# A change to a kernel

A Trainium2 kernel in Tile for eight cores. Each change is traced through the code before it is run; then its result is given, and at the end why.

## The inputs

From the reference program:

~~~python
kernel_name = 'mk_xattn_ffn_d1_seqx_r4_ec5ece'
~~~

The reference program's inputs, by name, type and shape, before any split over the cores:

~~~text
x: bfloat16 [8, 512, 256]
ctx_1024: bfloat16 [8, 1601, 256]
L0_xattn_Wq: bfloat16 [256, 256]
L0_xattn_bq: bfloat16 [256]
L0_xattn_Wk: bfloat16 [256, 256]
L0_xattn_bk: bfloat16 [256]
L0_xattn_Wv: bfloat16 [256, 256]
L0_xattn_bv: bfloat16 [256]
L0_xattn_Wo: bfloat16 [256, 256]
L0_xattn_bo: bfloat16 [256]
L0_ffn_w_gate: bfloat16 [704, 256]
L0_ffn_w_up: bfloat16 [704, 256]
L0_ffn_w_down: bfloat16 [256, 704]
~~~

## The kernel

This version passes the check below. Lines that stand in the diff are not repeated here, as marked.

~~~python
# ... lines 1 to 3 stand in the diff
F32 = mybir.dt.float32
BF = mybir.dt.bfloat16
I32 = mybir.dt.int32
ALU = mybir.AluOpType
ACTF = mybir.ActivationFunctionType
AX = mybir.AxisListType
ALL = ("core_a", "core_b", "hbm")
B, S, D, SK, H, HD, FI = 8, 512, 256, 1601, 16, 16, 704
NT = 13
HORD = (0, 2, 4, 6, 1, 3, 5, 7)
GROUPS = [list(range(8))]
BIG = float(2**22)
SHRINK = 1.0 + 2.0**-20
def input_shard_spec():
    return {
        "x": (ALL, None, None),
        "ctx_1024": (ALL, None, None),
        "L0_ffn_w_gate": (ALL, None),
        "L0_ffn_w_up": (ALL, None),
        "L0_ffn_w_down": (ALL, None),
# ... lines 24 to 171 stand in the diff
        with tc.collective(replica_groups=GROUPS, shared_outs=[wall[:]], sems=1) as cc:
            inc = cc.remote_dma_broadcast_einops(wall[:], wq_s[:], remote_sem=cc.sems[0], repeat="R p f -> S p R f")
            cc.wait_inc(cc.sems[0], inc, acquire=[wall[:]])
        wd = dp.tile([3, 8, 128, 176], BF, name="wd")
# ... lines 176 to 339 stand in the diff
~~~

## The check

Each version is built for the chip and then run in the instruction-level simulator with its race detector on. The run must end, and the outputs must be finite and agree with the reference within bounds. A version can fail by a data race, a semaphore race, a deadlock, NaN or inf, wrong values, a read of memory that it has not written, or a refusal by the build. The simulator fills memory that was never written with NaN and refuses most reads of bytes that still belong to an earlier tile. Tile gives a tile its slot at its first write; tiles of one tag take their slots in the order in which the code first writes them, while other ready work may be reordered; a deadlock over slots is found when the kernel is built.

## Change 1, to the kernel above

~~~diff
--- before.py
+++ after.py
@@ -1,3 +1,4 @@
+from contextlib import ExitStack
 import concourse.bass as bass
 from concourse import mybir
 from concourse.masks import make_identity
@@ -24,148 +25,191 @@
     }
 def kernel(tc, ins, outs):
     nc = tc.nc
+    ET = mybir.EngineType
+    with tc.sbuf_pool(name="const", bufs=1) as cp, tc.sbuf_pool(
+        name="work", bufs=2
+    ) as wp, tc.sbuf_pool(name="pt", bufs=5) as ptp, tc.psum_pool(
+        name="psM", bufs=1
+    ) as psM, tc.tile_pool(
+        name="dr", bufs=1, space=bass.MemoryType.DRAM
+    ) as dp:
+        with tc.manual_schedule(engines={ET.PE, ET.Activation, ET.DVE, ET.Pool}):
+            _kernel(tc, nc, ins, outs, cp, wp, ptp, psM, dp)
+def _kernel(tc, nc, ins, outs, cp, wp, ptp, psM, dp):
     x_d, ctx_d, out_d = ins["x"], ins["ctx_1024"], outs[0]
     V, A, G, T = nc.vector, nc.scalar, nc.gpsimd, nc.tensor
-    with tc.sbuf_pool(name="const", bufs=1) as cp, tc.sbuf_pool(
-        name="work", bufs=2
-    ) as wp, tc.sbuf_pool(name="pt", bufs=6) as ptp, tc.psum_pool(
-        name="psS", bufs=2
-    ) as psS, tc.psum_pool(name="psM", bufs=1) as psM, tc.tile_pool(
-        name="dr", bufs=1, space=bass.MemoryType.DRAM
-    ) as dp:
-        xs = cp.tile([128, 4, D], BF, name="xs")
-        nc.sync.dma_start(out=xs[:], in_=x_d[0].rearrange("(t p) d -> p t d", p=128))
-        wnat = {}
-        for i, k in enumerate(("Wq", "Wk", "Wv", "Wo")):
-            w = cp.tile([128, 2, D], BF, name="n" + k)
-            A.dma_start(out=w[:], in_=ins["L0_xattn_" + k][:, :].rearrange("(b p) d -> p b d", p=128))
-            wnat[k] = w
-        cx = cp.tile([128, 12, D], BF, name="cx")
-        cxl = cp.tile([65, D], BF, name="cxl")
-        csrc = ctx_d[0, 0:1536].rearrange("(p t) d -> p t d", t=12)
-        for i in range(3):
-            nc.sync.dma_start(out=cx[:, 4 * i : 4 * i + 4], in_=csrc[:, 4 * i : 4 * i + 4])
-        nc.sync.dma_start(out=cxl[:], in_=ctx_d[0, 1536:1601])
-        bcol = cp.tile([128, 4, 2], BF, name="bcol")
-        for i, k in enumerate(("bq", "bk", "bv")):
-            A.dma_start(out=bcol[:, i], in_=ins["L0_xattn_" + k][:].rearrange("(b p) -> p b", p=128), allow_slow_non_contiguous=True)
-        bo_b = cp.tile([128, D], BF, name="bo_b")
-        A.dma_start(out=bo_b[:], in_=ins["L0_xattn_bo"][:].unsqueeze(0).to_broadcast([128, D]))
-        wsh = cp.tile([128, 3, 11, 16], BF, name="wsh")
-        for i, k in enumerate(("w_gate", "w_up", "w_down")):
-            A.dma_start(
-                out=wsh[:, i],
-                in_=ins["L0_ffn_" + k][:, :].flatten().rearrange("(p n c) -> p n c", p=128, c=16),
+    xs = cp.tile([128, 4, D], BF, name="xs")
+    xsrc = x_d[0].rearrange("(t p) d -> p t d", p=128)
+    wnat = {k: cp.tile([128, 2, D], BF, name="n" + k) for k in ("Wq", "Wk", "Wv", "Wo")}
+    cx = cp.tile([128, 12, D], BF, name="cx")
+    cxl = cp.tile([65, D], BF, name="cxl")
+    csrc = ctx_d[0, 0:1536].rearrange("(p t) d -> p t d", t=12)
+    bcol = cp.tile([128, 4, 2], BF, name="bcol")
+    bo_b = cp.tile([128, D], BF, name="bo_b")
+    wsh = cp.tile([128, 3, 11, 16], BF, name="wsh")
+    def wload(eng, k):
+        eng.dma_start(out=wnat[k][:], in_=ins["L0_xattn_" + k][:, :].rearrange("(b p) d -> p b d", p=128))
+    def bload(i, k):
+        nc.sync.dma_start(
+            out=bcol[:, i], in_=ins["L0_xattn_" + k][:].rearrange("(b p) -> p b", p=128), allow_slow_non_contiguous=True
+        )
+    nc.sync.dma_start(out=xs[:, 0:2], in_=xsrc[:, 0:2])
+    wload(A, "Wq")
+    nc.sync.dma_start(out=cx[:, 0:4], in_=csrc[:, 0:4])
+    wload(A, "Wk")
+    bload(0, "bq")
+    bload(1, "bk")
+    wload(nc.sync, "Wv")
+    nc.sync.dma_start(out=cx[:, 4:8], in_=csrc[:, 4:8])
+    nc.sync.dma_start(out=cx[:, 8:12], in_=csrc[:, 8:12])
+    nc.sync.dma_start(out=cxl[:], in_=ctx_d[0, 1536:1601])
+    nc.sync.dma_start(out=xs[:, 2:4], in_=xsrc[:, 2:4])
+    for i, k in enumerate(("w_gate", "w_up", "w_down")):
+        nc.sync.dma_start(
+            out=wsh[:, i], in_=ins["L0_ffn_" + k][:, :].flatten().rearrange("(p n c) -> p n c", p=128, c=16)
+        )
+    wload(nc.sync, "Wo")
+    bload(2, "bv")
+    nc.sync.dma_start(out=bo_b[:], in_=ins["L0_xattn_bo"][:].unsqueeze(0).to_broadcast([128, D]))
+    warm = cp.tile([128, 1], F32, name="warm")
+    mhalf = cp.tile([128, 4], F32, name="mhalf")
+    G.memset(mhalf[:], -0.5)
+    A.activation(out=warm[:], in_=mhalf[:, 0:1], func=ACTF.Exp)
+    ident = cp.tile([128, 128], BF, name="ident")
+    make_identity(nc, ident[:])
+    pi = cp.tile([128, 1], I32, name="pi")
+    G.iota(pi[:], pattern=[[0, 1]], base=0, channel_multiplier=1)
+    vaug = cp.tile([128, NT, H, HD + 1], BF, name="vaug")
+    G.memset(vaug[:, :, :, HD : HD + 1], 1.0)
+    V.tensor_scalar(out=pi[:], in0=pi[:], scalar1=16, scalar2=4, op0=ALU.bitwise_and, op1=ALU.logical_shift_right)
+    msk = cp.tile([128, 2], F32, name="msk")
+    V.tensor_copy(out=msk[:, 1:2], in_=pi[:])
+    V.tensor_scalar(out=msk[:, 0:1], in0=msk[:, 1:2], scalar1=-1.0, scalar2=1.0, op0=ALU.mult, op1=ALU.add)
+    bcf = cp.tile([128, 2, 2], F32, name="bcf")
+    bqm = cp.tile([128, 2, 2], F32, name="bqm")
+    def rstd(mv, n):
+        ve = wp.tile([128, 2], F32, name="ve", tag="ve")
+        r = wp.tile([128, 2], F32, name="rs", tag="rs")
+        G.tensor_scalar(out=ve[:, :n], in0=mv[:, :n, 1], scalar1=1e-5, scalar2=1.0, op0=ALU.add, op1=ALU.mult)
+        G.tensor_tensor(out=r[:, :n], in0=ve[:, :n], in1=mhalf[:, :n], op=ALU.pow)
+        return r
+    xn = cp.tile([128, 4, D], BF, name="xn")
+    def ln1(t0):
+        st = wp.tile([128, 2, 6], F32, name="st", tag="st")
+        mv = wp.tile([128, 2, 2], F32, name="mv", tag="mv")
+        for t in range(2):
+            V.bn_stats(out=st[:, t], in_=xs[:, t0 + t])
+        for t in range(2):
+            V.bn_aggr(out=mv[:, t], in_=st[:, t])
+        r1 = rstd(mv, 2)
+        yield
+        for t in range(2):
+            V.tensor_scalar(
+                out=xn[:, t0 + t], in0=xs[:, t0 + t], scalar1=mv[:, t, 0:1], scalar2=r1[:, t : t + 1], op0=ALU.subtract, op1=ALU.mult
             )
-        ident = cp.tile([128, 128], BF, name="ident")
-        make_identity(nc, ident[:])
-        pi = cp.tile([128, 1], I32, name="pi")
-        G.iota(pi[:], pattern=[[0, 1]], base=0, channel_multiplier=1)
-        V.tensor_scalar(out=pi[:], in0=pi[:], scalar1=16, scalar2=4, op0=ALU.bitwise_and, op1=ALU.logical_shift_right)
-        msk = cp.tile([128, 2], F32, name="msk")
-        V.tensor_copy(out=msk[:, 1:2], in_=pi[:])
-        V.tensor_scalar(out=msk[:, 0:1], in0=msk[:, 1:2], scalar1=-1.0, scalar2=1.0, op0=ALU.mult, op1=ALU.add)
-        bcf = cp.tile([128, 3, 2], F32, name="bcf")
-        V.tensor_copy(out=bcf[:], in_=bcol[:, 0:3])
-        mhalf = cp.tile([128, 4], F32, name="mhalf")
-        G.memset(mhalf[:], -0.5)
-        vaug = cp.tile([128, NT, H, HD + 1], BF, name="vaug")
-        G.memset(vaug[:], 1.0)
-        def rstd(mv, n):
-            ve = wp.tile([128, 4], F32, name="ve", tag="ve")
-            r = wp.tile([128, 4], F32, name="rs", tag="rs")
-            G.tensor_scalar(out=ve[:, :n], in0=mv[:, :n, 1], scalar1=1e-5, scalar2=1.0, op0=ALU.add, op1=ALU.mult)
-            G.tensor_tensor(out=r[:, :n], in0=ve[:, :n], in1=mhalf[:, :n], op=ALU.pow)
-            return r
-        st = wp.tile([128, 4, 6], F32, name="st", tag="st")
-        mv = wp.tile([128, 4, 2], F32, name="mv", tag="mv")
-        for t in range(4):
-            V.bn_stats(out=st[:, t], in_=xs[:, t])
-            V.bn_aggr(out=mv[:, t], in_=st[:, t])
-        r1 = rstd(mv, 4)
-        xn = cp.tile([128, 4, D], BF, name="xn")
-        for t in range(4):
-            V.tensor_scalar(out=xn[:, t], in0=xs[:, t], scalar1=mv[:, t, 0:1], scalar2=r1[:, t : t + 1], op0=ALU.subtract, op1=ALU.mult)
-        wT = {}
-        def wtrans(k):
-            ps = psS.tile([128, 2, 256], BF, name="wtp", tag="S")
-            w = cp.tile([128, 2, D], BF, name="T" + k)
-            for ki in range(2):
-                for ob in range(2):
-                    T.transpose(out=ps[:, ki, ob * 128 : ob * 128 + 128], in_=wnat[k][:, ob, ki * 128 : ki * 128 + 128], identity=ident[:])
-            V.tensor_copy(out=w[:], in_=ps[:])
-            wT[k] = w
-        wtrans("Wq")
-        xnT = cp.tile([128, 2, S], BF, name="xnT")
-        ps = psS.tile([128, 2, S], BF, name="xtp", tag="S")
-        for ki in range(2):
-            for t in range(4):
-                T.transpose(out=ps[:, ki, t * 128 : t * 128 + 128], in_=xn[:, t, ki * 128 : ki * 128 + 128], identity=ident[:])
-        V.tensor_copy(out=xnT[:], in_=ps[:])
-        qz = cp.tile([128, 2, 2, S], BF, name="qz")
-        ps = psS.tile([128, 2, S], F32, name="qps", tag="S")
-        for b in range(2):
-            for ki in range(2):
-                T.matmul(ps[:, b], lhsT=wT["Wq"][:, ki, b * 128 : b * 128 + 128], rhs=xnT[:, ki], start=ki == 0, stop=ki == 1)
-            for par in range(2):
-                V.tensor_scalar(out=qz[:, b, par], in0=ps[:, b], scalar1=bcf[:, 0, b : b + 1], scalar2=msk[:, par : par + 1], op0=ALU.add, op1=ALU.mult)
-        wtrans("Wk")
-        wtrans("Wv")
-        cT = cp.tile([128, 2, SK], BF, name="cT")
-        kT = cp.tile([128, 2, SK], BF, name="kT")
-        def ctx_chunk(c):
-            n = 512 if c < 3 else 65
-            o = c * 512
-            ps = psS.tile([128, 2, 512], BF, name="ctp", tag="S")
+    def act_copy(out, in_):
+        A.activation(out=out, in_=in_, func=ACTF.Copy)
+    def dve_copy(out, in_):
+        V.tensor_copy(out=out, in_=in_)
+    wT = {k: cp.tile([128, 2, D], BF, name="T" + k) for k in wnat}
+    xnT = cp.tile([128, 2, S], BF, name="xnT")
+    qz = cp.tile([128, 2, 2, S], BF, name="qz")
+    cT = cp.tile([128, 2, SK], BF, name="cT")
+    kT = cp.tile([128, 2, SK], BF, name="kT")
+    def m_tile(shape, dt, name):
+        return psM.tile(shape, dt, name=name, tag="m")
+    def wtrans(k, pt, copy):
+        ps = pt([128, 2, 256], BF, "wtp")
+        for ki in range(2):
+            for ob in range(2):
+                T.transpose(out=ps[:, ki, ob * 128 : ob * 128 + 128], in_=wnat[k][:, ob, ki * 128 : ki * 128 + 128], identity=ident[:])
+        copy(wT[k][:], ps[:])
+    def xtrans(t0, pt, copy):
+        ps = pt([128, 2, 256], BF, "xtp")
+        for ki in range(2):
+            for t in range(2):
+                T.transpose(out=ps[:, ki, t * 128 : t * 128 + 128], in_=xn[:, t0 + t, ki * 128 : ki * 128 + 128], identity=ident[:])
+        copy(xnT[:, :, t0 * 128 : t0 * 128 + 256], ps[:])
+    def qproj(b, q0, pt, split):
+        ps = pt([128, 256], F32, "qps")
+        for ki in range(2):
+            T.matmul(ps[:], lhsT=wT["Wq"][:, ki, b * 128 : b * 128 + 128], rhs=xnT[:, ki, q0 : q0 + 256], start=ki == 0, stop=ki == 1)
+        V.tensor_scalar(out=qz[:, b, 0, q0 : q0 + 256], in0=ps[:], scalar1=bcf[:, 0, b : b + 1], scalar2=msk[:, 0:1], op0=ALU.add, op1=ALU.mult)
+        if split:
+            A.activation(out=qz[:, b, 1, q0 : q0 + 256], in_=ps[:], func=ACTF.Identity, scale=msk[:, 1:2], bias=bqm[:, b, 1:2])
+        else:
+            V.tensor_scalar(out=qz[:, b, 1, q0 : q0 + 256], in0=ps[:], scalar1=bcf[:, 0, b : b + 1], scalar2=msk[:, 1:2], op0=ALU.add, op1=ALU.mult)
+    def ctrans(c, pt, copies):
+        n = 512 if c < 3 else 65
+        o = c * 512
+        ps = pt([128, 2, 512], BF, "ctp")
+        for ki in range(2):
             for j in range(4 if c < 3 else 1):
                 src = cx[:, 4 * c + j] if c < 3 else cxl[:]
                 m = 128 if c < 3 else 65
-                for ki in range(2):
-                    T.transpose(out=ps[:, ki, j * 128 : j * 128 + m], in_=src[:, ki * 128 : ki * 128 + 128], identity=ident[:m, :m])
-            V.tensor_copy(out=cT[:, :, o : o + n], in_=ps[:, :, :n])
-            ps = psS.tile([128, 2, 512], F32, name="kps", tag="S")
-            for b in range(2):
-                for ki in range(2):
-                    T.matmul(ps[:, b, :n], lhsT=wT["Wk"][:, ki, b * 128 : b * 128 + 128], rhs=cT[:, ki, o : o + n], start=ki == 0, stop=ki == 1)
-                V.tensor_scalar(out=kT[:, b, o : o + n], in0=ps[:, b, :n], scalar1=bcf[:, 1, b : b + 1], scalar2=None, op0=ALU.add)
-            for j in range(0, 4 if c < 3 else 1, 2):
-                ps = psS.tile([128, 2, H, HD], F32, name="vps", tag="S")
-                nj = 2 if c < 3 else 1
-                m = 128 if c < 3 else 65
-                for jj in range(nj):
-                    kk = o + (j + jj) * 128
-                    for ki in range(2):
-                        T.matmul(ps[:m, jj], lhsT=cT[:, ki, kk : kk + m], rhs=wT["Wv"][:, ki], start=ki == 0, stop=ki == 1)
-                t0 = 4 * c + j
-                V.tensor_copy(out=vaug[:m, t0 : t0 + nj, :, :HD], in_=ps[:m, :nj])
-        for c in range(4):
-            ctx_chunk(c)
-        wtrans("Wo")
-        ps = psM.tile([128, D], F32, name="crow", tag="m")
-        for ki in range(2):
-            T.matmul(ps[:], lhsT=bcol[:, 2, ki : ki + 1].to_broadcast([128, 128]), rhs=wT["Wo"][:, ki], start=ki == 0, stop=ki == 1)
-        crow = cp.tile([128, D], F32, name="crow_sb")
-        V.tensor_tensor(out=crow[:], in0=ps[:], in1=bo_b[:], op=ALU.add)
-        xr = cp.tile([128, 4, D], F32, name="xr")
-        for t in range(4):
-            G.tensor_tensor(out=xr[:, t], in0=xs[:, t], in1=crow[:], op=ALU.add)
-        def quant(src, dst, nb, floor, tag):
-            P = 128
-            am = wp.tile([P, nb], F32, name="am", tag="am" + tag)
-            sc = wp.tile([P, nb], F32, name="sc", tag="sc" + tag)
-            rs = wp.tile([P, nb], F32, name="rq", tag="rq" + tag)
-            t = wp.tile([P, nb, 16], F32, name="qt", tag="qt" + tag)
-            M = wp.tile([P, nb, 16], F32, name="qM", tag="qM" + tag)
-            V.tensor_reduce(out=am[:], in_=src, axis=AX.X, op=ALU.max, apply_absolute_value=True)
-            V.tensor_scalar(out=sc[:], in0=am[:], scalar1=1.0 / 6.0, scalar2=floor, op0=ALU.mult, op1=ALU.max)
-            V.tensor_scalar(out=rs[:], in0=sc[:], scalar1=SHRINK, scalar2=None, op0=ALU.mult)
-            V.reciprocal(out=rs[:], in_=rs[:])
-            V.tensor_tensor(out=t[:], in0=src, in1=rs[:].unsqueeze(2).to_broadcast([P, nb, 16]), op=ALU.mult)
-            V.tensor_scalar(out=M[:].bitcast(I32), in0=t[:].bitcast(I32), scalar1=0x7FFFFFFF, scalar2=None, op0=ALU.bitwise_and)
-            V.tensor_scalar(out=M[:], in0=M[:], scalar1=1.0, scalar2=BIG, op0=ALU.max, op1=ALU.mult)
-            V.tensor_tensor(out=t[:], in0=t[:], in1=M[:], op=ALU.add)
-            V.tensor_tensor(out=t[:], in0=t[:], in1=M[:], op=ALU.subtract)
-            V.tensor_tensor(out=dst, in0=t[:], in1=sc[:].unsqueeze(2).to_broadcast([P, nb, 16]), op=ALU.mult)
+                T.transpose(out=ps[:, ki, j * 128 : j * 128 + m], in_=src[:, ki * 128 : ki * 128 + 128], identity=ident[:m, :m])
+        if len(copies) == 1:
+            copies[0](cT[:, :, o : o + n], ps[:, :, :n])
+        else:
+            for ki in range(2):
+                copies[ki](cT[:, ki, o : o + n], ps[:, ki, :n])
+    def kproj(c, b, pt, act):
+        n = 512 if c < 3 else 65
+        o = c * 512
+        ps = pt([128, 512], F32, "kps")
+        for ki in range(2):
+            T.matmul(ps[:, :n], lhsT=wT["Wk"][:, ki, b * 128 : b * 128 + 128], rhs=cT[:, ki, o : o + n], start=ki == 0, stop=ki == 1)
+        if act:
+            A.activation(out=kT[:, b, o : o + n], in_=ps[:, :n], func=ACTF.Identity, bias=bcf[:, 1, b : b + 1])
+        else:
+            V.tensor_scalar(out=kT[:, b, o : o + n], in0=ps[:, :n], scalar1=bcf[:, 1, b : b + 1], scalar2=None, op0=ALU.add)
+    def vproj(t0, pt, copy):
+        nj, m = (2, 128) if t0 < 12 else (1, 65)
+        ps = pt([128, 2, H, HD], F32, "vps")
+        for j in range(nj):
+            kk = (t0 + j) * 128
+            for ki in range(2):
+                T.matmul(ps[:m, j], lhsT=cT[:, ki, kk : kk + m], rhs=wT["Wv"][:, ki], start=ki == 0, stop=ki == 1)
+        copy(vaug[:m, t0 : t0 + nj, :, :HD], ps[:m, :nj])
+    with tc.psum_pool(name="psP", bufs=6) as psP:
+        def p_tile(shape, dt, name):
+            return psP.tile(shape, dt, name=name, tag="p")
+        ln = ln1(0)
+        next(ln)
+        wtrans("Wq", p_tile, act_copy)
+        wtrans("Wk", p_tile, act_copy)
+        ctrans(0, p_tile, (act_copy, dve_copy))
+        for _ in ln:
+            pass
+        xtrans(0, p_tile, dve_copy)
+        V.tensor_copy(out=bcf[:], in_=bcol[:, 0:2])
+        V.tensor_tensor(out=bqm[:], in0=bcf[:, 0].unsqueeze(2).to_broadcast([128, 2, 2]), in1=msk[:].unsqueeze(1).to_broadcast([128, 2, 2]), op=ALU.mult)
+        kproj(0, 0, p_tile, True)
+        wtrans("Wv", p_tile, act_copy)
+        qproj(0, 0, p_tile, True)
+    def quant(src, dst, nb, floor, tag, last=False):
+        P = 128
+        am = wp.tile([P, nb], F32, name="am", tag="am" + tag)
+        sc = wp.tile([P, nb], F32, name="sc", tag="sc" + tag)
+        rs = wp.tile([P, nb], F32, name="rq", tag="rq" + tag)
+        t = wp.tile([P, nb, 16], F32, name="qt", tag="qt" + tag)
+        M = wp.tile([P, nb, 16], F32, name="qM", tag="qM" + tag)
+        V.tensor_reduce(out=am[:], in_=src, axis=AX.X, op=ALU.max, apply_absolute_value=True)
+        V.tensor_scalar(out=sc[:], in0=am[:], scalar1=1.0 / 6.0, scalar2=floor, op0=ALU.mult, op1=ALU.max)
+        V.tensor_scalar(out=rs[:], in0=sc[:], scalar1=SHRINK, scalar2=None, op0=ALU.mult)
+        V.reciprocal(out=rs[:], in_=rs[:])
+        V.tensor_tensor(out=t[:], in0=src, in1=rs[:].unsqueeze(2).to_broadcast([P, nb, 16]), op=ALU.mult)
+        V.tensor_scalar(out=M[:].bitcast(I32), in0=t[:].bitcast(I32), scalar1=0x7FFFFFFF, scalar2=None, op0=ALU.bitwise_and)
+        V.tensor_scalar(out=M[:], in0=M[:], scalar1=1.0, scalar2=BIG, op0=ALU.max, op1=ALU.mult)
+        E = V if last else G
+        E.tensor_tensor(out=t[:], in0=t[:], in1=M[:], op=ALU.add)
+        E.tensor_tensor(out=t[:], in0=t[:], in1=M[:], op=ALU.subtract)
+        E.tensor_tensor(out=dst, in0=t[:], in1=sc[:].unsqueeze(2).to_broadcast([P, nb, 16]), op=ALU.mult)
+    gT = cp.tile([128, 2, 2, FI], BF, name="gT")
+    dT = cp.tile([128, 6, D], BF, name="dT")
+    gn = [cp.tile([128, 6, D], BF, name="gn%d" % k) for k in range(2)]
+    dn = cp.tile([128, 2, FI], BF, name="dn")
+    def weights_gather():
         wq_s = cp.tile([128, 528], BF, name="wq_s")
         quant(wsh[:].rearrange("p k n c -> p (k n) c"), wq_s[:].rearrange("p (n c) -> p n c", c=16), 33, 1e-12, "w")
         wall = cp.tile([128, 8, 528], BF, name="wall")
@@ -176,164 +220,270 @@
         for k in range(3):
             nc.sync.dma_start(out=wd[k].rearrange("r p f -> p r f"), in_=wall[:, :, k * 176 : k * 176 + 176])
         wfl = wd[:].rearrange("k r p f -> k (r p f)")
-        gT = cp.tile([128, 2, 2, FI], BF, name="gT")
-        dT = cp.tile([128, 6, D], BF, name="dT")
         for k in range(2):
-            gn = cp.tile([128, 6, D], BF, name="gn%d" % k)
             gsrc = wfl[k].rearrange("(o d) -> o d", d=D)
-            nc.sync.dma_start(out=gn[:, 0:5], in_=gsrc[0:640].rearrange("(t p) d -> p t d", p=128))
-            nc.sync.dma_start(out=gn[0:64, 5], in_=gsrc[640:704])
+            nc.sync.dma_start(out=gn[k][:, 0:5], in_=gsrc[0:640].rearrange("(t p) d -> p t d", p=128))
+            nc.sync.dma_start(out=gn[k][0:64, 5], in_=gsrc[640:704])
+        nc.sync.dma_start(out=dn[:], in_=wfl[2].rearrange("(b p i) -> p b i", b=2, p=128))
+    def gtrans(k, ki):
+        ps = m_tile([128, 768], BF, "gtp")
+        for t in range(6):
+            m = 128 if t < 5 else 64
+            T.transpose(out=ps[:, t * 128 : t * 128 + m], in_=gn[k][:m, t, ki * 128 : ki * 128 + 128], identity=ident[:m, :m])
+        V.tensor_copy(out=gT[:, ki, k], in_=ps[:, :FI])
+    def dtrans(hh):
+        ps = m_tile([128, 3, D], BF, "dtp")
+        for t in range(3):
+            m = 128 if hh * 3 + t < 5 else 64
+            for b in range(2):
+                T.transpose(out=ps[:m, t, b * 128 : b * 128 + 128], in_=dn[:, b, (hh * 3 + t) * 128 : (hh * 3 + t) * 128 + m], identity=ident[:])
+        if hh == 0:
+            V.tensor_copy(out=dT[:, 0:3], in_=ps[:])
+        else:
+            V.tensor_copy(out=dT[:, 3:5], in_=ps[:, 0:2])
+            V.tensor_copy(out=dT[:64, 5], in_=ps[:64, 2])
+    crow = cp.tile([128, D], F32, name="crow_sb")
+    xr = cp.tile([128, 4, D], F32, name="xr")
+    def const_row():
+        ps = m_tile([128, D], F32, "crow")
+        for ki in range(2):
+            T.matmul(ps[:], lhsT=bcol[:, 2, ki : ki + 1].to_broadcast([128, 128]), rhs=wT["Wo"][:, ki], start=ki == 0, stop=ki == 1)
+        V.tensor_tensor(out=crow[:], in0=ps[:], in1=bo_b[:], op=ALU.add)
+        for t in range(4):
+            G.tensor_tensor(out=xr[:, t], in0=xs[:, t], in1=crow[:], op=ALU.add)
+    def rest():
+        mt, dc = m_tile, dve_copy
+        vproj(0, mt, dc)
+        yield
+        vproj(2, mt, dc)
+        yield
+        for c in (1, 2, 3):
+            ctrans(c, mt, (dc,))
+            yield
+            kproj(c, 0, mt, False)
+            yield
+            vproj(4 * c, mt, dc)
+            yield
+            if c < 3:
+                vproj(4 * c + 2, mt, dc)
+                yield
+        qproj(1, 0, mt, False)
+        yield
+        for c in range(4):
+            kproj(c, 1, mt, False)
+            yield
+        weights_gather()
+        yield
+        yield
+        ln = ln1(2)
+        next(ln)
+        yield
+        yield
+        for _ in ln:
+            pass
+        xtrans(2, mt, dc)
+        yield
+        qproj(0, 256, mt, False)
+        yield
+        qproj(1, 256, mt, False)
+        yield
+        wtrans("Wo", mt, dc)
+        yield
+        const_row()
+        yield
+        for k in range(2):
             for ki in range(2):
-                ps = psM.tile([128, 768], BF, name="gtp", tag="m")
-                for t in range(6):
-                    m = 128 if t < 5 else 64
-                    T.transpose(out=ps[:, t * 128 : t * 128 + m], in_=gn[:m, t, ki * 128 : ki * 128 + 128], identity=ident[:m, :m])
-                V.tensor_copy(out=gT[:, ki, k], in_=ps[:, :FI])
-        dn = cp.tile([128, 2, FI], BF, name="dn")
-        nc.sync.dma_start(out=dn[:], in_=wfl[2].rearrange("(b p i) -> p b i", b=2, p=128))
+                gtrans(k, ki)
+                yield
         for hh in range(2):
-            ps = psM.tile([128, 3, D], BF, name="dtp", tag="m")
-            for t in range(3):
-                m = 128 if hh * 3 + t < 5 else 64
-                for b in range(2):
-                    T.transpose(out=ps[:m, t, b * 128 : b * 128 + 128], in_=dn[:, b, (hh * 3 + t) * 128 : (hh * 3 + t) * 128 + m], identity=ident[:])
-            if hh == 0:
-                V.tensor_copy(out=dT[:, 0:3], in_=ps[:])
-            else:
-                V.tensor_copy(out=dT[:, 3:5], in_=ps[:, 0:2])
-                V.tensor_copy(out=dT[:64, 5], in_=ps[:64, 2])
-        def attention(q0, n, O):
-            nq = n // 128
-            per = 512 // n
-            acc = None
-            pending = []
-            def flush():
-                nonlocal acc
-                b, blocks, pt, rows = pending.pop(0)
-                for bi, (h, ts) in enumerate(blocks):
-                    for ti, t in enumerate(ts):
-                        for qt in range(nq):
-                            first = state["first"]
-                            state["first"] = False
-                            T.matmul(
-                                acc[:, qt, h],
-                                lhsT=pt[:rows, bi, ti * n + qt * 128 : ti * n + qt * 128 + 128],
-                                rhs=vaug[:rows, t, b * 8 + h],
-                                start=first,
-                                stop=t == 12,
-                                skip_group_check=True,
-                            )
-            state = {}
-            for b in range(2):
-                groups = []
-                cur = []
-                for hs in (HORD[:4], HORD[4:]):
-                    for t0 in range(0, 12, per):
-                        for h in hs:
-                            cur.append((h, list(range(t0, t0 + per))))
-                            if len(cur) == 3:
-                                groups.append((cur, 128))
-                                cur = []
-                assert not cur
-                tl = [(h, [12]) for h in HORD]
-                groups += [(tl[0:3], 65), (tl[3:6], 65), (tl[6:8], 65)]
-                state["first"] = True
-                acc = psM.tile([128, nq, 8, HD + 1], F32, name="acc", tag="acc")
-                for blocks, rows in groups:
-                    sp = psS.tile([128, 3, 512], F32, name="S", tag="S")
-                    pt = ptp.tile([128, 3, 512], BF, name="P", tag="P")
-                    w = n * len(blocks[0][1])
-                    for bi, (h, ts) in enumerate(blocks):
-                        r = 32 * (h // 2)
-                        for ti, t in enumerate(ts):
-                            T.matmul(
-                                sp[:rows, bi, ti * n : ti * n + n],
-                                lhsT=kT[r : r + 32, b, t * 128 : t * 128 + rows],
-                                rhs=qz[r : r + 32, b, h % 2, q0 : q0 + n],
-                                start=True,
-                                stop=True,
-                                tile_position=(r, 0),
-                            )
-                    nb = len(blocks)
-                    A.activation(out=pt[:rows, :nb, :w], in_=sp[:rows, :nb, :w], func=ACTF.Exp, scale=0.25)
-                    if pending:
-                        flush()
-                    pending.append((b, blocks, pt, rows))
-                flush()
-                rec = wp.tile([128, nq, 8], F32, name="rec", tag="rec")
-                V.reciprocal(out=rec[:], in_=acc[:, :, :, HD])
-                V.tensor_tensor(
-                    out=O[:, :, b * 128 : b * 128 + 128].rearrange("p q (h d) -> p q h d", d=HD),
-                    in0=acc[:, :, :, :HD],
-                    in1=rec[:].unsqueeze(3).to_broadcast([128, nq, 8, HD]),
-                    op=ALU.mult,
-                )
-        def ffn(qt, O, last):
-            def pm(shape, dt, name):
-                if last:
-                    return psS.tile(shape, dt, name=name, tag="S")
-                return psM.tile(shape, dt, name=name, tag="m")
-            def transp(src, nblk, name):
-                ps = pm([128, nblk, 128], BF, name + "p")
-                o = wp.tile([128, nblk, 128], BF, name=name, tag=name)
-                for i in range(nblk):
-                    w = min(128, src.shape[1] - i * 128)
-                    T.transpose(out=ps[:w, i], in_=src[:, i * 128 : i * 128 + w], identity=ident[:])
-                    if w < 128:
-                        V.tensor_copy(out=o[:, :i], in_=ps[:, :i])
-                        V.tensor_copy(out=o[:w, i], in_=ps[:w, i])
-                        return o
-                V.tensor_copy(out=o[:], in_=ps[:])
-                return o
-            oT = transp(O, 2, "oT")
-            ps = pm([128, D], F32, "aps")
-            for ki in range(2):
-                T.matmul(ps[:], lhsT=oT[:, ki], rhs=wT["Wo"][:, ki], start=ki == 0, stop=ki == 1)
-            x2 = wp.tile([128, D], F32, name="x2", tag="x2")
-            V.tensor_tensor(out=x2[:], in0=ps[:], in1=xr[:, qt], op=ALU.add)
-            st = wp.tile([128, 6], F32, name="st2", tag="st2")
-            mv = wp.tile([128, 1, 2], F32, name="mv2", tag="mv2")
-            V.bn_stats(out=st[:], in_=x2[:])
-            V.bn_aggr(out=mv[:, 0], in_=st[:])
-            r = rstd(mv, 1)
-            xm = wp.tile([128, 16, 16], F32, name="xm", tag="xm")
-            V.tensor_scalar(out=xm[:].rearrange("p a b -> p (a b)"), in0=x2[:], scalar1=mv[:, 0, 0:1], scalar2=r[:, 0:1], op0=ALU.subtract, op1=ALU.mult)
-            xq = wp.tile([128, D], BF, name="xq", tag="xq")
-            quant(xm[:], xq[:].rearrange("p (a b) -> p a b", b=16), 16, 1e-12, "x")
-            xT = transp(xq, 2, "xT")
-            hq = wp.tile([128, FI], BF, name="hq", tag="hq")
-            npc = 2 if last else 4
-            cw = FI // npc
-            for c in range(npc):
-                if last:
-                    ps = psS.tile([128, 2, 512], F32, name="gu", tag="S")
-                else:
-                    ps = psM.tile([128, 2, 256], F32, name="gu", tag="m")
+            dtrans(hh)
+            yield
+    def ffn(qt, O, last, psS):
+        def pm(shape, dt, name):
+            if last:
+                return psS.tile(shape, dt, name=name, tag="S")
+            return m_tile(shape, dt, name)
+        def transp(src, nblk, name):
+            ps = pm([128, nblk, 128], BF, name + "p")
+            o = wp.tile([128, nblk, 128], BF, name=name, tag=name)
+            for i in range(nblk):
+                w = min(128, src.shape[1] - i * 128)
+                T.transpose(out=ps[:w, i], in_=src[:, i * 128 : i * 128 + w], identity=ident[:])
+                if w < 128:
+                    V.tensor_copy(out=o[:, :i], in_=ps[:, :i])
+                    V.tensor_copy(out=o[:w, i], in_=ps[:w, i])
+                    return o
+            V.tensor_copy(out=o[:], in_=ps[:])
+            return o
+        oT = transp(O, 2, "oT")
+        yield
+        ps = pm([128, D], F32, "aps")
+        for ki in range(2):
+            T.matmul(ps[:], lhsT=oT[:, ki], rhs=wT["Wo"][:, ki], start=ki == 0, stop=ki == 1)
+        x2 = wp.tile([128, D], F32, name="x2", tag="x2")
+        V.tensor_tensor(out=x2[:], in0=ps[:], in1=xr[:, qt], op=ALU.add)
+        st = wp.tile([128, 6], F32, name="st2", tag="st2")
+        mv = wp.tile([128, 1, 2], F32, name="mv2", tag="mv2")
+        V.bn_stats(out=st[:], in_=x2[:])
+        V.bn_aggr(out=mv[:, 0], in_=st[:])
+        r = rstd(mv, 1)
+        yield
+        xm = wp.tile([128, 16, 16], F32, name="xm", tag="xm")
+        V.tensor_scalar(out=xm[:].rearrange("p a b -> p (a b)"), in0=x2[:], scalar1=mv[:, 0, 0:1], scalar2=r[:, 0:1], op0=ALU.subtract, op1=ALU.mult)
+        xq = wp.tile([128, D], BF, name="xq", tag="xq")
+        quant(xm[:], xq[:].rearrange("p (a b) -> p a b", b=16), 16, 1e-12, "x", last)
+        yield
+        yield
+        xT = transp(xq, 2, "xT")
+        yield
+        hq = wp.tile([128, FI], BF, name="hq", tag="hq")
+        cw = FI // 4
+        for hh in range(2):
+            h2 = wp.tile([128, 22, 16], F32, name="h2", tag="h2")
+            h2f = h2[:].rearrange("p a b -> p (a b)")
+            for j in range(2):
+                c = 2 * hh + j
+                ps = pm([128, 2, 256], F32, "gu")
                 for k in range(2):
                     for ki in range(2):
-                        T.matmul(ps[:, k, :cw], lhsT=xT[:, ki], rhs=gT[:, ki, k, c * cw : c * cw + cw], start=ki == 0 and (last or k == 0), stop=ki == 1, skip_group_check=True)
+                        T.matmul(ps[:, k, :cw], lhsT=xT[:, ki], rhs=gT[:, ki, k, c * cw : c * cw + cw], start=ki == 0 and k == 0, stop=ki == 1, skip_group_check=True)
                 th = wp.tile([128, cw], F32, name="th", tag="th")
-                h2 = wp.tile([128, cw // 16, 16], F32, name="h2", tag="h2")
-                h2f = h2[:].rearrange("p a b -> p (a b)")
                 A.activation(out=th[:], in_=ps[:, 0, :cw], func=ACTF.Tanh, scale=0.5)
                 V.scalar_tensor_tensor(out=th[:], in0=th[:], scalar=1.0, in1=ps[:, 0, :cw], op0=ALU.add, op1=ALU.mult)
-                V.tensor_tensor(out=h2f, in0=th[:], in1=ps[:, 1, :cw], op=ALU.mult)
-                quant(h2[:], hq[:, c * cw : c * cw + cw].rearrange("p (a b) -> p a b", b=16), cw // 16, 2e-12, "h")
-            hT = transp(hq, 6, "hT")
-            ps = pm([128, D], F32, "dps")
-            for t in range(6):
-                m = 128 if t < 5 else 64
-                T.matmul(ps[:], lhsT=hT[:m, t], rhs=dT[:m, t], start=t == 0, stop=t == 5)
-            y = wp.tile([128, D], BF, name="y", tag="y")
-            V.scalar_tensor_tensor(out=y[:], in0=ps[:], scalar=0.5, in1=x2[:], op0=ALU.mult, op1=ALU.add)
-            ev = cp.tile([128, 8, D], BF, name="every%d" % qt)
-            with tc.collective(replica_groups=GROUPS, shared_outs=[ev[:]], sems=1) as cc:
-                inc = cc.remote_dma_broadcast_einops(ev[:], y[:], remote_sem=cc.sems[0], repeat="R p f -> S p R f")
-                cc.wait_inc(cc.sems[0], inc, acquire=[ev[:]])
-            nc.sync.dma_start(out=out_d[:, qt * 128 : qt * 128 + 128, :].rearrange("r p d -> p r d"), in_=ev[:])
-        for q0, n in ((0, 256), (256, 128), (384, 128)):
-            O = wp.tile([128, n // 128, D], BF, name="O", tag="O")
-            attention(q0, n, O)
-            for i in range(n // 128):
-                qt = q0 // 128 + i
-                ffn(qt, O[:, i], qt == 3)
+                V.tensor_tensor(out=h2f[:, j * cw : j * cw + cw], in0=th[:], in1=ps[:, 1, :cw], op=ALU.mult)
+                if j == 1:
+                    quant(h2[:], hq[:, hh * 2 * cw : hh * 2 * cw + 2 * cw].rearrange("p (a b) -> p a b", b=16), 22, 2e-12, "h", last)
+                yield
+        yield
+        hT = transp(hq, 6, "hT")
+        yield
+        ps = pm([128, D], F32, "dps")
+        for t in range(6):
+            m = 128 if t < 5 else 64
+            T.matmul(ps[:], lhsT=hT[:m, t], rhs=dT[:m, t], start=t == 0, stop=t == 5)
+        y = wp.tile([128, D], BF, name="y", tag="y")
+        V.scalar_tensor_tensor(out=y[:], in0=ps[:], scalar=0.5, in1=x2[:], op0=ALU.mult, op1=ALU.add)
+        ev = cp.tile([128, 8, D], BF, name="every%d" % qt)
+        with tc.collective(replica_groups=GROUPS, shared_outs=[ev[:]], sems=1) as cc:
+            inc = cc.remote_dma_broadcast_einops(ev[:], y[:], remote_sem=cc.sems[0], repeat="R p f -> S p R f")
+            cc.wait_inc(cc.sems[0], inc, acquire=[ev[:]])
+        nc.sync.dma_start(out=out_d[:, qt * 128 : qt * 128 + 128, :].rearrange("r p d -> p r d"), in_=ev[:])
+    def make_groups():
+        out = []
+        for ci, (q0, n) in enumerate(((0, 256), (256, 128), (384, 128))):
+            per = 512 // n
+            for b in range(2):
+                banks = []
+                for c in range(3):
+                    for hs in (HORD[:4], HORD[4:]):
+                        for t0 in range(4 * c, 4 * c + 4, per):
+                            for h in hs:
+                                banks.append([(h, t0 + j, j * n) for j in range(per)])
+                gs = [(banks[i : i + 3], 128, 512) for i in range(0, len(banks), 3)]
+                tl = [[(2 * k, 12, 0), (2 * k + 1, 12, n)] for k in range(4)]
+                gs += [(tl[0:2], 65, 2 * n), (tl[2:4], 65, 2 * n)]
+                for i, g in enumerate(gs):
+                    out.append((ci, q0, n, b, i == 0, i == len(gs) - 1) + g)
+        return out
+    es = ExitStack()
+    psS = es.enter_context(tc.psum_pool(name="psS", bufs=2))
+    groups = make_groups()
+    pts = {}
+    Os = {}
+    acc = None
+    def emit_qk(i):
+        ci, q0, n, b, first, last, banks, rows, w = groups[i]
+        sp = psS.tile([128, 3, 512], F32, name="S", tag="S")
+        pt = ptp.tile([128, 3, 512], BF, name="P", tag="P")
+        for bi, bank in enumerate(banks):
+            for h, t, col in bank:
+                r = 32 * (h // 2)
+                T.matmul(
+                    sp[:rows, bi, col : col + n],
+                    lhsT=kT[r : r + 32, b, t * 128 : t * 128 + rows],
+                    rhs=qz[r : r + 32, b, h % 2, q0 : q0 + n],
+                    start=True,
+                    stop=True,
+                    tile_position=(r, 0),
+                    skip_group_check=True,
+                )
+        nb = len(banks)
+        A.activation(out=pt[:rows, :nb, :w], in_=sp[:rows, :nb, :w], func=ACTF.Exp, scale=0.25)
+        pts[i] = pt
+    def emit_av(i):
+        nonlocal acc
+        ci, q0, n, b, first, last, banks, rows, w = groups[i]
+        nq = n // 128
+        pt = pts.pop(i)
+        if first:
+            acc = psM.tile([128, nq, 8, HD + 1], F32, name="acc", tag="acc")
+        st = first
+        for bi, bank in enumerate(banks):
+            for h, t, col in bank:
+                for q in range(nq):
+                    T.matmul(
+                        acc[:, q, h],
+                        lhsT=pt[:rows, bi, col + q * 128 : col + q * 128 + 128],
+                        rhs=vaug[:rows, t, b * 8 + h],
+                        start=st,
+                        stop=t == 12,
+                        skip_group_check=True,
+                    )
+                    st = False
+        if last:
+            if b == 0:
+                Os[ci] = wp.tile([128, nq, D], BF, name="O", tag="O%d" % ci)
+            rec = wp.tile([128, nq, 8], F32, name="rec", tag="rec%d" % nq)
+            V.reciprocal(out=rec[:], in_=acc[:, :, :, HD])
+            V.tensor_tensor(
+                out=Os[ci][:, :, b * 128 : b * 128 + 128].rearrange("p q (h d) -> p q h d", d=HD),
+                in0=acc[:, :, :, :HD],
+                in1=rec[:].unsqueeze(3).to_broadcast([128, nq, 8, HD]),
+                op=ALU.mult,
+            )
+            return b == 1
+        return False
+    side = [rest()]
+    waiting = []
+    turn = 0
+    def run_side():
+        nonlocal turn
+        while side:
+            g = side[turn % len(side)]
+            try:
+                next(g)
+                turn += 1
+                return
+            except StopIteration:
+                side.remove(g)
+    def start_ffn(ci):
+        if ci == 0:
+            side.extend([ffn(0, Os[0][:, 0], False, psS), ffn(1, Os[0][:, 1], False, psS)])
+        elif ci == 1:
+            side.append(ffn(2, Os[1][:, 0], False, psS))
+    emit_qk(0)
+    emit_qk(1)
+    queue = [0, 1]
+    for i in range(2, len(groups) + 2):
+        if i < len(groups):
+            emit_qk(i)
+            queue.append(i)
+        k = 1 if len(queue) <= 3 else 2
+        if queue and groups[queue[0]][4] and queue[0] > 0 and len(queue) == 3 and i < len(groups):
+            k = 0
+        done = None
+        for _ in range(k):
+            if queue:
+                j = queue.pop(0)
+                if emit_av(j):
+                    done = groups[j][0]
+        run_side()
+        if done is not None:
+            start_ffn(done)
+    while queue:
+        emit_av(queue.pop(0))
+    while side:
+        run_side()
+    for _ in ffn(3, Os[2][:, 0], True, psS):
+        pass
+    es.close()
~~~

### Trace

1. The diff in its order.
 - Imports: `ExitStack` is added.
 - `kernel`: the body moves into `_kernel` under `tc.manual_schedule(engines={PE, Activation, DVE, Pool})`. `psS` leaves the outer pools and `pt` goes from 6 to 5 bufs.
 - Loads: reordered and split; `xs` and `cx` arrive in pieces.
 - Setup: `vaug` was set whole by `G.memset(vaug[:], 1.0)`; now only `vaug[:, :, :, HD : HD + 1]` is. `bcf` shrinks to two rows and `bqm` is new.
 - Projections become helpers: `wtrans`, `xtrans`, `qproj`, `ctrans`, `kproj`, `vproj`.
 - Prologue: pool `psP`, 6 bufs, tag "p".
 - Weights, FFN and remaining projections become generators: `rest()`, `ffn()`.
 - Attention: a flat group list, `emit_qk`, `emit_av`, with `run_side()` at the end of each trip.

2. PSUM space. Prologue tiles are at most `[128, 2, 512]` BF or `[128, 512]` F32, 2048 bytes, one bank each: 6 for `psP`. `psM` has tag "m" (largest 2048 bytes, one bank) and "acc" (2*8*17*4 = 1088 bytes, one bank). That is 8 in all. `psP` closes before `psS` opens with 2 × 3 banks, again 8. Space closes.

3. Does the prologue read anything unwritten? `wtrans("Wq")` and `wtrans("Wk")` fill `wT`. `ctrans(0)` fills `cT[:, :, 0:512]` on two engines, each into its own `ki` half. `ln1(0)` is resumed before `xtrans(0)`, so `xn` tiles 0 and 1 exist. `bcf` and `bqm` precede `kproj(0, 0)` and `qproj(0, 0, ..., True)`, whose Identity activation computes msk*ps + bq*msk, as the VectorE form does. After the prologue `kT[:, 0, 0:512]` and `qz[:, 0, :, 0:256]` are written. No `vproj` is called there, so the value part of `vaug` is still empty.

4. Group list for ci=0, b=0: n=256, per=2. For c=0 the banks are 2 head sets × 2 values of `t0` × 4 heads = 16, numbered 0 to 15. Within a head set, banks 0 to 3 are t=0,1 and banks 4 to 7 are t=2,3. Group g takes banks 3g to 3g+2. Group 0: heads 0, 2, 4 at t=0,1. Group 1: head 6 at t=0,1, then heads 0, 2 at t=2,3. Group 5: bank 15, then banks 16 and 17, which are c=1, t=4,5. A full b has 48 banks, 16 groups, plus 2 tail groups.

5. Row tiles and banks. Each main bank of a group holds one head, hence one row tile r; a tail bank holds heads 2k and 2k+1, both at r=32k. The Trainium skill's PSUM page forbids different row tiles in one bank at once; no bank here mixes them. `start=True` on the second column range clears bits only, and each of these matmuls is complete in itself. Closed.

6. First trip, i=2. `emit_qk(0)` and `emit_qk(1)` have run outside the loop, and read only t=0..3 of b=0, which is written. In the trip: `emit_qk(2)`, queue [0, 1, 2]. `k = 1 if len(queue) <= 3 else 2` gives 1. The `k = 0` line needs `queue[0] > 0`; it is 0, so k stays 1. `emit_av(0)` is traced, and only then `run_side()`.

7. Who has written `vaug` by `emit_av(0)`? It uses `rhs=vaug[:rows, t, b * 8 + h]`, 17 columns, at t=0 and 1, heads 0, 2, 4. The only earlier writer is the memset of column 16. The writer of columns 0 to 15 is `copy(vaug[:m, t0 : t0 + nj, :, :HD], ...)` inside `vproj(0, mt, dc)`, the first statement of `rest()`. `rest()` is a generator: creating `side = [rest()]` executes none of it, and its first `next` is the `run_side()` at the end of trip i=2. Could the prologue or `emit_qk` have advanced it? Neither calls `run_side`. So the read is traced before the write. Tile derives dependencies from program order, so the later `vproj` is a write after a read; it waits for the matmul rather than feeding it. PE order is also the written one under `manual_schedule`.

8. Does this recur? Trip i=3: `emit_av(1)` reads t=2,3 for heads 0 and 2; `vproj(2)` is the second `next`, at the end of that same trip. Again the read comes first. Trip i=4 calls `ctrans(1)`. Trip i=5 begins with `emit_qk(5)`, which reads `kT[0:32, 0, 512:640]` for bank 16; `kproj(1, 0)` is the fourth `next`, at the end of trip 5. A third read precedes its writer.

9. Middle trips. `kproj(2, 0)` is call 8, at i=9, before group 10 needs it. `kproj(3, 0)` is call 12, i=13, before tail group 16. `vproj(4)` is call 5, i=6, and `emit_av(5)` comes at i=7. `qproj(1, 0)` is call 14 and `kproj(0, 1)` call 15, i=16, before group 18. `qproj(1, 256)` is call 25, i=26, before group 36. These are in order; only the opening is one trip late.

10. Slots at the end. `x2` has 2 bufs, and `ffn(2)` could ask for a third while `ffn(0)` and `ffn(1)` are near their last steps, around i=58. The margin is thin, but it lies far after trip 2 and would matter only at build.

11. Could the old whole-tile `memset` have hidden the fault of step 7? With it, ones would have been read, giving wrong values. With the narrowed memset, columns 0 to 15 of `vaug` are memory no instruction wrote. They are in a bufs=1 pool whose tile is its own, so the bytes are fresh and filled with NaN.

12. Forecast. The fault of step 7 is certain on every schedule and is met first: the matmul of group 0 reads `vaug` value columns before any write, followed by the same in group 1 and by `kT` in group 5. The kernel should fail on a read of unwritten memory; a NaN report is the nearest other form of the same fault, and the slot question of step 10 ranks behind.

Verdict before the run: it reads memory that it has not written, or goes out of bounds (chance of passing: 4 in 100).

### Result

The version deadlocked.

~~~text
concourse.bass_interp.DeadlockException: Deadlock detected!
Tile x2_2069 (needed by I-2070, InstTensorTensor from kernel.py::324) is waiting for a slot of tag 'x2' (without tag= or offset=, a tile's tag is its name) of pool 'work' (bufs=2); all of that tag's slots are held by x2_1322, x2_1362.
Tile dps_2106 (needed by I-2107, InstMatmult from kernel.py::363) is waiting for a slot of tag 'm' of pool 'psM' (bufs=1); all of that tag's slots are held by aps_2066.
If the tiles on a line above must be live at the same time, raise bufs= for their tag or give some of them another tag.
Core 0, ins I-2073, InstBNStats from kernel.py::327 deadlocked waiting for instruction I-2070, InstTensorTensor from kernel.py::324 to complete in instruction I-2073
Core 0, ins I-2074, InstBNStatsAggregate from kernel.py::328 deadlocked waiting for instruction I-2073, InstBNStats from kernel.py::327 to complete in instruction I-2074
Core 0, ins I-2077, InstTensorScalarPtr from kernel.py::93 deadlocked waiting for instruction I-2074, InstBNStatsAggregate from kernel.py::328 to complete in instruction I-2077
Core 0, ins I-2078, InstTensorTensor from kernel.py::94 deadlocked waiting for instruction I-2077, InstTensorScalarPtr from kernel.py::93 to complete in instruction I-2078
Core 0, ins I-2108, InstMatmult from kernel.py::363 deadlocked waiting for instruction I-2107, InstMatmult from kernel.py::363 to start in instruction I-2108
Core 0, ins I-2109, InstMatmult from kernel.py::363 deadlocked waiting for instruction I-2108, InstMatmult from kernel.py::363 to start in instruction I-2109
Core 0, ins I-2114, InstTensorScalarPtr from kernel.py::365 deadlocked wait
~~~

## Trying a fix

Step 10 reached the place: x2_2069 (I-2070) needs a third 'x2' slot beside x2_1322 and x2_1362, while dps_2106 needs the 'm' slot that aps_2066 holds. The third needs room; steps 7 and 8's late writers need one earlier call. The message is cut.

~~~diff
--- before.py
+++ after.py
@@ -321,5 +321,5 @@
         for ki in range(2):
             T.matmul(ps[:], lhsT=oT[:, ki], rhs=wT["Wo"][:, ki], start=ki == 0, stop=ki == 1)
-        x2 = wp.tile([128, D], F32, name="x2", tag="x2")
+        x2 = wp.tile([128, D], F32, name="x2", tag="x2%d" % (qt // 2))
         V.tensor_tensor(out=x2[:], in0=ps[:], in1=xr[:, qt], op=ALU.add)
         st = wp.tile([128, 6], F32, name="st2", tag="st2")
@@ -464,4 +464,5 @@
     emit_qk(0)
     emit_qk(1)
+    run_side()
     queue = [0, 1]
     for i in range(2, len(groups) + 2):
~~~

Tiles 0 and 1 keep two x2 slots and tiles 2 and 3 get two others, so aps_2066 can be drained, for 2 KiB more per partition. The call before the loop puts vproj(0) ahead of emit_av(0), vproj(2) ahead of emit_av(1) and kproj(1, 0) ahead of emit_qk(5); later producers also move one trip earlier. The other FFN tags never need three live tiles. A hidden fault in the collectives or the numerics remains the risk. Chance of passing: 85 in 100.

The patched version passed the check.

The run confirms that the two hunks together pass; the patched version was not run on a chip. The new tag cures the slot cycle without added order and gives up 2 KiB per partition. The `run_side()` hunk was not run alone, so the unwritten reads rest on the code. By reading, a third `x2` slot would also do for the slot cycle, and for the unwritten reads so would calling `vproj(0)` and `vproj(2)` in the prologue, with `kproj(1, 0)` at least a trip earlier.

## Why change 1 failed

A slot is freed only after its tile's last access, here a reader; the rule is Tile's, and the message shows which tiles hold the slots. For `x2` that reader is `in1=x2[:]` in the `y` line, which needs `dps` and so the single "m" slot. Before the change `ffn` was a plain function, each call traced to its `y` before the next, so two `x2` slots sufficed.

On a chip. The build stops while the instructions are being ordered, so no program exists and nothing reaches a chip.

The trace in hindsight. Step 10 reached the place and dropped it: "The margin is thin, but it lies far after trip 2 and would matter only at build." It named the third `x2` but not the "m" slot that `dps` needs, and it ranked faults by trip, although the build precedes any run. Step 12's ranking, with step 7's fault "met first", is therefore false.

It also never counted turns. `rest()` has 33 yields, so `turn` is 33 when `ffn(0)` and `ffn(1)` start after trip 37. Trips 38 to 57 give each 10 steps, and `turn` reaches 53. `emit_av(55)` in trip 57 starts `ffn(2)`. Trip 58 (53 % 3 = 2) runs its step 1, trips 59 and 60 run step 11 of the other two, and trip 61 (56 % 3 = 2) traces its `aps` and `x2`. `ffn(0)` reaches `dps` and `y` only in trip 62.

The second fault, in steps 7 and 8, holds on reading: `emit_av(0)` is traced before `vproj(0)`. No run reported it. In the patched version `turn` still stands at 33 when the first two `ffn` start, so the early call leaves the interleaving of the `ffn` generators alone, and the new tag is what removes the slot cycle.

To carry over. When plain calls become interleaved generators, count turns until the last access of each tile that lives across yields, and compare the live tiles with `bufs`, following any other full tag that the release needs, such as a tag with one slot. Rank a slot cycle found at build above any fault of the run.
